# A change to a kernel

A Trainium2 kernel in raw Bass. Each change is traced through the code before it is run; then its result is given, and at the end why.

## The inputs

The reference program's inputs, by name, type and shape:

~~~text
x: float32 [64, 64, 128]
ctx_1024: float32 [64, 64, 128]
g_xattn: float32 [1]
g_ffn: float32 [1]
L0_xattn_ln1_g: float32 [128]
L0_xattn_ln1_b: float32 [128]
L0_xattn_ln2_g: float32 [128]
L0_xattn_ln2_b: float32 [128]
L0_xattn_Wq: float32 [128, 128]
L0_xattn_Wk: float32 [128, 128]
L0_xattn_Wv: float32 [128, 128]
L0_xattn_Wfc: float32 [128, 128]
L0_ffn_Wg: float32 [128, 8]
L0_ffn_Ws1: float32 [128, 256]
L0_ffn_Ws3: float32 [128, 256]
L0_ffn_Ws2: float32 [256, 128]
L0_ffn_We1: float32 [8, 128, 256]
L0_ffn_We3: float32 [8, 128, 256]
L0_ffn_We2: float32 [8, 256, 128]
~~~

## The kernel

This version passes the check below. Parts that the changes do not touch are left out, as marked.

~~~python
from contextlib import ExitStack
import concourse.bass as bass
from concourse import mybir
ALU = mybir.AluOpType
ACT = mybir.ActivationFunctionType
AX_X = mybir.AxisListType.X
F32 = mybir.dt.float32
F32R = mybir.dt.float32r
I32 = mybir.dt.int32
P = 128
EPS = 1e-5
def gated_attention_and_experts(nc, x, ctx_in, g_xattn, g_ffn, ln1_g, ln1_b, ln2_g, ln2_b,
                                wq, wk, wv, wfc, wg, ws1, ws3, ws2, we1, we3, we2, out, w_dram):
    B, L, D = x.shape
    E, _, F = we1.shape
    HEADS = 16
    HD = D // HEADS
    SCALE = float(HD) ** -0.5
    NT = B * L // P
    HG = HEADS // 2
    CG = HG * HD
    NE = E + 1
    FH = F // P
    CH = 4
    NC = NT // CH
    CT = CH * P
    UP = 2 * F
    EW = UP + FH * D
    WALL = NE * EW
    WSL = 2 * P
    SPLITS = WALL // WSL
    WS_FROM = NT - 1 - SPLITS
    T = B * L
# ... lines 34 to 48 stand in the diff
    assert B % 2 == 0 and L == 64 and D == P and WALL % WSL == 0 and 0 < WS_FROM < 6 and T % ROWS == 0 and NT == 32
# ... lines 50 to 63 stand in the diff
        xT_hi = sb("xT_hi", [P, NC, CT], F32R)
        xT_lo = sb("xT_lo", [P, NC, CT], F32R)
        wq_sb = sb("wq_sb", [P, D])
        wk_sb = sb("wk_sb", [P, D])
# ... lines 68 to 74 left out
        ident = sb("ident", [P, P])
        head_ab = sb("head_ab", [P, 2, HG])
        head_mask = sb("head_mask", [P, HG])
        stats = sb("stats", [P, 2, 6])
        mv = sb("mv", [P, 2, 2, 2])
# ... lines 80 to 82 left out
        rstd_b = sb("rstd_b", [P, 2, 2])
        scale_in = sb("scale_in", [P, 2, 2])
        minus_half = sb("minus_half", [P, 2])
        eps = sb("eps", [P, 2])
        norm = sb("norm", [P, 2, 2, D])
# ... lines 88 to 100 left out
        mv2 = sb("mv2", [P, 2, 2])
        xT_f32 = sb("xT_f32", [P, 2, D])
        order = sb("order", [P, E])
        top1 = sb("top1", [P, NT])
# ... lines 105 to 111 stand in the diff
        place = sb("place", [P, E * GT])
        carry = sb("carry", [P, NG + 1, E])
# ... lines 114 to 147 stand in the diff
        p_x2_turn = ps[:, 6, 0:D]
        p_x2_late = ps[:, 7, 0:D]
        p_q = ps[:, 1, 0:P]
        p_v = ps[:, 1, 256:256 + 2 * CG].rearrange("p (a h d) -> p a h d", a=2, d=HD)
# ... lines 152 to 157 left out
        p_totals = ps[:, 7, 2 * D + 64:2 * D + 64 + E]
        p_logit = ps[:, 7, 2 * D:2 * D + NT * E].rearrange("p (t e) -> p t e", e=E)
        x_in = [sem(f"x_in{i}") for i in range(4)]
        c_in = [sem(f"c_in{i}") for i in range(4)]
# ... lines 162 to 203 left out
        xn2_turned = sem("xn2_turned")
        xT_lo_ready = sem("xT_lo_ready")
        w_hi_ready = sem("w_hi_ready")
        w_split = sem("w_split")
        logits_ready = sem("logits_ready")
        gate_exp = sem("gate_exp")
        route = sem("route")
        g_ready = sem("g_ready")
# ... lines 212 to 218 stand in the diff
        rows_zero = sem("rows_zero")
        tables_ready = sem("tables_ready")
        table_step = sem("table_step")
# ... lines 222 to 225 left out
        slots_ready = sem("slots_ready")
        scattered = sem("scattered")
        wbuf_in = [sem(f"wbuf{i}_in") for i in range(WBUF)]
        xrows_in = [sem(f"xrows{i}_in") for i in range(XBUF)]
        rows_turned = sem("rows_turned")
        rows_hi = sem("rows_hi")
        rows_lo = sem("rows_lo")
        low_done = sem("low_done")
        yT_ready = sem("yT_ready")
# ... lines 235 to 240 stand in the diff
        block = stack.enter_context(nc.Block())
        FIRST, LAST = -3, NT + 5
# ... lines 243 to 253 left out
        def within(i):
            return not isinstance(i, int) or 0 <= i < NT
        def reused(i, n=2):
# ... lines 257 to 266 stand in the diff
        def w_down(n, low, f):
# ... lines 268 to 274 stand in the diff
        def splits(t):
            return not isinstance(t, int) or WS_FROM <= t < WS_FROM + SPLITS
# ... lines 277 to 295 stand in the diff
                    sp.wait_ge(w_in, 64)
            blocks = xs.rearrange("(n p r) d -> n p (r d)", p=P, r=ZROWS)
            def load_slice(j):
                if j >= RING:
                    sp.wait_ge(w_split, j - RING + 1)
                e, part = divmod(j, 3)
                if part < 2:
                    src = ((we1, we3)[part][e] if e < E else (ws1, ws3)[part])
                    to = w_raw[:, j % RING, :]
                else:
                    src = (we2[e] if e < E else ws2).rearrange("(h f) d -> f h d", f=P)
# ... lines 307 to 351 stand in the diff
                sp.dma_start(ot[:, o, :], x_sb[:, o, :]).then_inc(out_done, 16)
            sp.wait_ge(out_done, 16 * NC)
        @block.gpsimd
        def _(pool):
            pool.memset(ident[:, :], 0.0).then_inc(ident_zero, 1)
# ... lines 357 to 364 left out
            pool.affine_select(out=head_ab[:, :, :], in_=head_ab[:, :, :], compare_op=ALU.is_ge, fill=0.0,
                               base=HD - 1, pattern=[[CG, 2], [HD, HG]], channel_multiplier=-1).then_inc(mask_step, 1)
            pool.wait_ge(mask_step, 3)
            pool.tensor_tensor(head_mask[:, :], head_ab[:, 0, :], head_ab[:, 1, :], ALU.add).then_inc(mask_ready, 1)
            pool.wait_ge(mask_ready, 1)
            pool.iota(order[:, :], [[-1, E]], base=E, channel_multiplier=0,
                      allow_small_or_imprecise_dtypes=True).then_inc(consts_ready, 1)
            pool.memset(minus_half[:, :], -0.5)
            pool.memset(eps[:, :], EPS).then_inc(scale_step, 1)
# ... lines 374 to 385 stand in the diff
                                   pattern=[[-1, P]], channel_multiplier=1)
                pool.affine_select(out=earlier[:, :, :], in_=earlier[:, :, :], compare_op=ALU.is_ge, fill=0.0, base=-1,
                                   pattern=[[1, E], [-1, E]], channel_multiplier=0)
                for n, t in begins.items():
# ... lines 390 to 398 stand in the diff
                    pool.wait_ge(rows_zero, 16 * (XALL // (P * ZROWS)))
                for k in range(2):
                    pool.indirect_dma_start(out=xs, out_offset=bass.IndirectOffsetOnAxis(pos[:, k, i:i + 1], 0),
                                            in_=c_sb[:, i, :], in_offset=None).then_inc(scattered, 16)
            def variance_late(i, b):
                pool.wait_ge(aggr2_done, i + 1)
                pool.tensor_tensor(var_b_eps[:, 1:2], mv2[:, b, 1:2], eps[:, 0:1], ALU.add).then_inc(var2_done, 1)
# ... lines 406 to 411 left out
            def step(t, b):
# ... lines 413 to 460 left out
                if splits(t):
                    pool.wait_ge(w_hi_ready, t - WS_FROM + 1)
                    s = w_slice(t)
                    pool.tensor_tensor(w_lo[:, s], w_raw[:, (t - WS_FROM) % RING, :], w_hi[:, s].bitcast(F32),
                                       ALU.subtract).then_inc(w_split, 1)
                i = t - 3
                if isinstance(t, int) and t >= NT and within(i):
                    variance_late(i, m)
# ... lines 469 to 504 stand in the diff
                act.dma_start(t[:, :], src).then_inc(w_in, 16)
            for k, src in enumerate((ln1_g, ln1_b, ln2_g, ln2_b)):
# ... lines 507 to 512 left out
            def gate_exponentials(g):
                t0, t1 = GROUPS[g]
                if g > 0:
                    act.wait_ge(pos_ready, g)
                act.wait_ge(logits_ready, t1)
                act.activation(by_tile(gate_tmp[:, 0, 0:(t1 - t0) * E]), p_logit[:, t0:t1, :], ACT.Exp,
                               scale=-1.0).then_inc(gate_exp, 1)
# ... lines 520 to 587 left out
            def silu(n):
                for f in range(FH):
                    act.wait_ge(g_ready, n * FH + f + 1)
                    if n > 0:
                        act.wait_ge(h_done, (n - 1) * FH + f + 1)
                    else:
                        act.wait_ge(o_ready, NT)
                    act.activation(act_g[:, f, :], ps[:, up_bank(f, 0), :], ACT.Silu).then_inc(silu_done, 1)
            def high(n):
                for f in range(FH):
                    act.wait_ge(h_done, n * FH + f + 1)
                    if n >= 2:
# ... lines 600 to 607 stand in the diff
                if n >= 2:
                    act.wait_ge(y_turned, n - 1)
                act.activation(yT[:, n % 2, :], ps[:, 4 + n % 2, :], ACT.Copy).then_inc(yT_ready, 1)
            def unit(n):
# ... lines 612 to 626 stand in the diff
            dve.wait_ge(v_static, 1)
# ... lines 628 to 630 left out
            def then(instruction):
                count[0] += 1
                instruction.then_inc(route, 1)
                dve.wait_ge(route, count[0])
            def routing(g, part):
# ... lines 636 to 649 left out
                if part == 0:
                    if g == 0:
                        then(dve.tensor_scalar(gate3[:, :], gate[:, 1:2], 1.0 / 3.0, None, ALU.mult))
                        dve.wait_ge(tables_ready, 1)
                        dve.wait_ge(consts_ready, 2)
                    dve.wait_ge(gate_exp, g + 1)
                    then(dve.tensor_scalar(gt, gt, 1.0, None, ALU.add))
                    then(dve.reciprocal(gt, gt))
                    then(dve.tensor_reduce(top1[:, tiles], gt, AX_X, ALU.max))
# ... lines 659 to 664 stand in the diff
                    pick(gt2, top2[:, tiles], pick2)
                if part == 4:
# ... lines 667 to 673 left out
            def places(g):
                t0, t1 = GROUPS[g]
                tiles, m = slice(t0, t1), t1 - t0
                pick1, pick2, key = (by_tile(gate_tmp[:, k, 0:m * E]) for k in (2, 3, 4))
                at = place[:, 0:E * m].rearrange("p (e t) -> p e t", e=E)
                dve.wait_ge(ranked, g + 1)
                then(dve.tensor_tensor(at, p_rank[:, 0:E * m].rearrange("p (e t) -> p e t", e=E),
                                       region[:, :].unsqueeze(2).broadcast_to([P, E, m]), ALU.add))
                at = place[:, 0:E * m].rearrange("p (e t) -> p t e", e=E)
                then(dve.tensor_tensor(key, at, pick1, ALU.mult))
                then(dve.tensor_reduce(rank[:, tiles], key, AX_X, ALU.add))
                dve.tensor_copy(pos[:, 0, tiles], rank[:, tiles])
                then(dve.tensor_tensor(key, at, pick2, ALU.mult))
                then(dve.tensor_reduce(share[:, tiles], key, AX_X, ALU.add))
                dve.tensor_copy(pos[:, 1, tiles], share[:, tiles]).then_inc(pos_ready, 1)
            def shares():
# ... lines 690 to 722 stand in the diff
            def step(t, b):
                m = 1 - b
                for g, last in enumerate(COUNT_STEP):
# ... lines 726 to 753 left out
                if within(i):
                    dve.bn_stats(stats2[:, :], x_sb[:, i, :]).then_inc(stats2_done, 1)
                i = t + 3
                if within(i):
                    for k in range(4):
# ... lines 759 to 765 stand in the diff
                i = t - 4
                if within(i):
                    if within(t + 2):
# ... lines 769 to 781 stand in the diff
                                             op0=ALU.mult, op1=ALU.add).then_inc(x2_ready, 1)
# ... lines 783 to 800 left out
                if within(i):
# ... lines 802 to 804 left out
                    for s in range(2):
                        r = slice(L * s, L * s + L)
                        last = dve.tensor_tensor(
# ... lines 808 to 810 left out
                    last.then_inc(attn_ready, 1)
            def hidden(n):
                for f in range(FH):
# ... lines 814 to 879 stand in the diff
            combine()
        @block.tensor
        def _(pe):
            pe.wait_ge(consts_ready, 1)
            pe.wait_ge(w_in, 64)
            def count_before(g):
                t0, t1 = GROUPS[g]
                m = (t1 - t0) * E
                pe.wait_ge(counted, g + 1)
                pe.matmul(p_rank[:, 0:m], not_before[:, :], chosen[:, 0:m], start=True, stop=False)
                pe.matmul(p_rank[:, 0:m], ones[:, :], so_far[:, 0:m], start=False, stop=False)
                pe.matmul(p_rank[:, 0:m].rearrange("p (e t) -> p e t", e=E), ones[:, :],
                          carry[:, g, :].unsqueeze(2).broadcast_to([P, E, t1 - t0]), start=False,
                          stop=True).then_inc(ranked, 1)
            def step(t, b):
# ... lines 895 to 914 left out
                if within(t):
                    for g in range(2):
                        for s in range(2):
                            c = slice(CG * g, CG * g + CG)
                            o = slice(L * s, L * s + L)
                            last = pe.matmul(ps[o, 2 + g, :], qT[c, b, o],
                                             k_mask[c, b, s, :, :].rearrange("p h k -> p (h k)"), start=True, stop=True)
                    last.then_inc(s_ready, 1)
                if within(t - 3) or within(t - 6):
                    pe.wait_ge(x2_ready, min(t - 2, NT) if isinstance(t, int) else t - 2)
# ... lines 925 to 930 stand in the diff
                if within(i):
# ... lines 932 to 970 left out
                if within(i):
                    pe.wait_ge(xn2_ready, i + 1)
                    if not within(t + 1) and reused(i, 1):
# ... lines 974 to 980 stand in the diff
                    pe.wait_ge(probT_done, i * 2 + 2)
                    if reused(i, 1):
                        pe.wait_ge(attn_ready, i)
                    for hp in range(NHP):
                        last = pe.matmul(p_o[:, hp, :, :].rearrange("p b v -> p (b v)"), probT[:, m, hp, :],
                                         v_mov[:, m, hp, :, :].rearrange("p b v -> p (b v)"), start=True, stop=True)
                    last.then_inc(o_ready, 1)
            def up_half(n, f):
                c = x_chunk(n)
                for which, done in ((1, u_ready), (0, g_ready)):
                    if n > 0:
                        pe.wait_ge(h_done if which else silu_done, (n - 1) * FH + f + 1)
                    o = ps[:, up_bank(f, which), :]
                    pe.matmul(o, w_up(n, False, which, f), xT_hi[:, c, :], start=True, stop=False)
# ... lines 995 to 1014 stand in the diff
                    hi = h_hi[:, m, f, :]
                    pe.matmul(o, w_down(n, False, f), hi, start=f == 0, stop=False)
                    pe.matmul(o, w_down(n, True, f), hi, start=False, stop=False)
# ... lines 1018 to 1031 stand in the diff
                if n == 0:
                    pe.wait_ge(xT_f32_ready, NT - 3)
                else:
                    pe.wait_ge(y_taken, n)
                for k in range(CH):
                    last = pe.transpose(ps[:, 6, k * P:(k + 1) * P], yT[:, n % 2, k * P:(k + 1) * P], ident[:, :])
                last.then_inc(y_turned, 1)
            def first():
                pe.wait_ge(xT_f32_ready, NT - 4)
                up_half(0, 1)
            def unit(n):
                if n == TAIL_UNIT + 1:
# ... lines 1044 to 1051 stand in the diff
                down(n)
                if n >= TURN_FROM:
                    turn_sums(n - 1)
            attention_steps(step, first, unit)
            expert_units(unit)
            turn_sums(UNITS - 1)
_INS = ['x', 'ctx_1024', 'g_xattn', 'g_ffn', 'L0_xattn_ln1_g', 'L0_xattn_ln1_b', 'L0_xattn_ln2_g', 'L0_xattn_ln2_b',
        'L0_xattn_Wq', 'L0_xattn_Wk', 'L0_xattn_Wv', 'L0_xattn_Wfc', 'L0_ffn_Wg', 'L0_ffn_Ws1', 'L0_ffn_Ws3',
        'L0_ffn_Ws2', 'L0_ffn_We1', 'L0_ffn_We3', 'L0_ffn_We2']
_OUTS = [((64, 64, 128), 'float32')]
# ... lines 1062 to 1078 left out
    got = tuple(r.results[0][f"out_{i}_dram"] for i in range(len(_OUTS)))
    return got[0]
~~~

## The check

Each version is built for the chip and then run in the instruction-level simulator with its race detector on. The run must end, and the outputs must be finite and agree with the reference within bounds. A version can fail by a data race, a semaphore race, a deadlock, NaN or inf, wrong values, a read of memory that it has not written, or a refusal by the build. The simulator fills memory that was never written with NaN and refuses most reads of bytes that still belong to an earlier tile.

## Change 1, to the kernel above

~~~diff
--- before.py
+++ after.py
@@ -34,15 +34,19 @@
     ROWS = CT
     SLOTS = (2 * T + E * (ROWS - 1)) // ROWS
     JMAX = T // ROWS
-    XROWS = (E - 1) * T + SLOTS * ROWS
-    ZROWS = 16
+    DYN = SLOTS - E
+    XROWS = (E - 1) * T + (DYN + 1) * ROWS
+    XW = D + 2
+    ZROWS = 8
+    YROWS = 2 * T + P * ZROWS
     XALL = -(-XROWS // (P * ZROWS)) * P * ZROWS
     WBUF = 3
     RING = 6
     XBUF = 4
     SHARED = NC
+    BEFORE = 6
     UNITS = SHARED + SLOTS
-    GROUPS = [(0, 16), (16, 24), (24, 32)]
+    GROUPS = [(0, 8), (8, 16), (16, 24), (24, 28), (28, 32)]
     NG = len(GROUPS)
     VW = 2 * HD + 2
     NHP = HEADS // 2
@@ -50,14 +54,15 @@
     xt = x.rearrange("(t b) l d -> (b l) t d", b=2)
     ct = ctx_in.rearrange("(t b) l d -> (b l) t d", b=2)
     ot = out.rearrange("(t b) l d -> (b l) t d", b=2)
-    xs = nc.dram_tensor("expert_rows", (XALL, D), F32).ap()
+    xs = nc.dram_tensor("expert_rows", (XALL, XW), F32).ap()
+    ys = nc.dram_tensor("token_sums", (YROWS, D), F32).ap()
     with ExitStack() as stack:
         def sb(name, shape, dt=F32):
             return stack.enter_context(nc.sbuf_tensor(name, shape, dt))
         def sem(name):
             return stack.enter_context(nc.semaphore(name))
         x_sb = sb("x_sb", [P, NT, D])
-        c_sb = sb("c_sb", [P, NT, D])
+        c_sb = sb("c_sb", [P, NT, XW])
         w_raw = sb("w_raw", [P, RING, WSL])
         w_hi = sb("w_hi", [P, WALL], F32R)
         w_lo = sb("w_lo", [P, WALL], F32R)
@@ -105,7 +110,7 @@
         top2 = sb("top2", [P, NT])
         rank = sb("rank", [P, NT])
         share = sb("share", [P, NT])
-        GT = 16
+        GT = max(z - a for a, z in GROUPS)
         gate_tmp = sb("gate_tmp", [P, 5, GT * E])
         chosen = sb("chosen", [P, E * GT])
         so_far = sb("so_far", [P, E * GT])
@@ -114,34 +119,38 @@
         pos = sb("pos", [P, 2, NT], I32)
         ones = sb("ones", [P, P])
         not_before = sb("not_before", [P, P])
-        begins = {n: sb(f"begins{n}", [P, E * n]) for n in (8, 16)}
+        zeros = sb("zeros", [P, ZROWS * XW])
+        begins = {n: sb(f"begins{n}", [P, E * n]) for n in (4, 8)}
         region = sb("region", [P, E])
-        steps512 = sb("steps512", [P, JMAX])
+        steps512 = sb("steps512", [P, JMAX - 1])
         earlier = sb("earlier", [P, E, E])
-        slot_id = sb("slot_id", [P, SLOTS])
-        slot_less = sb("slot_less", [P, SLOTS])
-        cmp_j = sb("cmp_j", [P, E, JMAX])
+        slot_id = sb("slot_id", [P, DYN])
+        slot_less = sb("slot_less", [P, DYN])
+        cmp_j = sb("cmp_j", [P, E, JMAX - 1])
         cmp_e = sb("cmp_e", [P, E, E])
-        cmp_s = sb("cmp_s", [P, SLOTS, E])
+        cmp_s = sb("cmp_s", [P, DYN, E])
         n_slots = sb("n_slots", [P, E])
         slot_from = sb("slot_from", [P, E])
-        slot_e = sb("slot_e", [P, SLOTS])
-        slot_c = sb("slot_c", [P, SLOTS])
-        slot_w = sb("slot_w", [P, SLOTS], I32)
-        slot_row = sb("slot_row", [P, SLOTS], I32)
+        slot_e = sb("slot_e", [P, DYN])
+        slot_c = sb("slot_c", [P, DYN])
+        slot_at = sb("slot_at", [P, DYN])
+        slot_w = sb("slot_w", [P, DYN], I32)
+        slot_row = sb("slot_row", [P, DYN], I32)
+        second = sb("second", [P, 2, CH])
+        y_at = sb("y_at", [P, SLOTS, CH], I32)
         wbuf_hi = sb("wbuf_hi", [P, WBUF, EW], F32R)
         wbuf_lo = sb("wbuf_lo", [P, WBUF, EW], F32R)
         h = prob[:, :, :, :].rearrange("p b h k -> p (b h k)")[:, 0:FH * CT].rearrange("p (f q) -> p f q", f=FH)
         yrows = prob[:, :, :, :].rearrange("p b h k -> p (b h k)")[:, FH * CT:2 * FH * CT].rearrange("p (m q) -> p m q", m=2)
         act_g = probT[:, :, :, :].rearrange("p b h q -> p (b h q)")[:, 0:FH * CT].rearrange("p (f q) -> p f q", f=FH)
         yT = k_mask[:, :, :, :, :].rearrange("p b s h k -> p (b s h k)")[:, 0:2 * CT].rearrange("p (m q) -> p m q", m=2)
-        xrows = c_sb[:, 0:XBUF * CH, :].rearrange("p (m k) d -> p m (k d)", m=XBUF)
+        xrows = c_sb[:, 0:XBUF * CH, :].rearrange("p (m k) d -> p m k d", m=XBUF)
+        got1 = c_sb[:, :, :].rearrange("p t d -> p (t d)")[:, 0:NT * D].rearrange("p (t d) -> p t d", d=D)
         got2 = xT_lo[:, :, :].bitcast(F32).rearrange("p c (k d) -> p (c k) d", d=D)
         h_hi = sb("h_hi", [P, 2, FH, CT], F32R)
         h_lo = sb("h_lo", [P, 2, FH, CT], F32R)
         def by_tile(v):
             return v.rearrange("p (t e) -> p t e", e=E)
-        zeros = h_lo[:, :, :, :].bitcast(F32).rearrange("p m f q -> p (m f q)")
         ps = stack.enter_context(nc.psum_tensor("ps", [P, 8, 512], F32))
         p_in = ps[:, 0, 0:2 * D].rearrange("p (a d) -> p a d", a=2)
         p_x2 = ps[:, 0, 2 * D:3 * D]
@@ -212,7 +221,6 @@
         u_ready = sem("u_ready")
         h_done = sem("h_done")
         h_hi_done = sem("h_hi_done")
-        h_lo_done = sem("h_lo_done")
         y_ready = sem("y_ready")
         silu_done = sem("silu_done")
         zeros_set = sem("zeros_set")
@@ -235,6 +243,9 @@
         y_turned = sem("y_turned")
         y_taken = sem("y_taken")
         ys_stored = [sem(f"ys{i}_stored") for i in range(2)]
+        second_found = sem("second_found")
+        scaled = sem("scaled")
+        shares_ready = sem("shares_ready")
         got = [sem(f"got{c}") for c in range(NC)]
         first_added = sem("first_added")
         result_ready = sem("result_ready")
@@ -257,10 +268,16 @@
             return not isinstance(i, int) or i >= n
         def up_bank(f, which):
             return 2 * (1 - f) + which
+        def slot_of(n):
+            return n - BEFORE if BEFORE <= n < BEFORE + SLOTS else None
+        def chunk_of(n):
+            return n if n < BEFORE else n - SLOTS
         def w_of(n, low):
-            if n < SHARED:
-                return (w_lo if low else w_hi)[:, E * EW:NE * EW]
-            return (wbuf_lo if low else wbuf_hi)[:, (n - SHARED) % WBUF, :]
+            s = slot_of(n)
+            if s is not None and s >= E:
+                return (wbuf_lo if low else wbuf_hi)[:, (s - E) % WBUF, :]
+            e = E if s is None else s
+            return (w_lo if low else w_hi)[:, e * EW:(e + 1) * EW]
         def w_up(n, low, which, f):
             at = which * F + f * P
             return w_of(n, low)[:, at:at + P]
@@ -268,7 +285,7 @@
             at = UP + f * D
             return w_of(n, low)[:, at:at + D]
         def x_chunk(n):
-            return n if n < SHARED else (n - SHARED) % 2
+            return chunk_of(n) if slot_of(n) is None else slot_of(n) % 2
         def xT_tile(t, i):
             flat = t[:, :, :].rearrange("p c t -> p (c t)")
             return flat[:, i * P:(i + 1) * P] if isinstance(i, int) else flat[:, bass.ts(i, P)]
@@ -277,19 +294,24 @@
         def w_slice(t):
             t = t - WS_FROM
             return slice(t * WSL, (t + 1) * WSL) if isinstance(t, int) else bass.ts(t, WSL)
-        GATE_STEP = [22, 30, None]
-        COUNT_STEP = [24, 32, None]
-        RANK_STEP = [25, 33, None]
+        GATE_STEP = [14, 22, 30, 34, None]
+        COUNT_STEP = [16, 24, 32, 36, None]
+        RANK_STEP = [17, 25, 33, 37, None]
         TAIL_UNIT = 4
         TURN_FROM = 1
         SLOT_AHEAD = 2
+        def scatter_tiles(t):
+            if 18 <= t < NT:
+                return range(t - 18, t - 17)
+            return {NT: [14], NT + 1: [15], NT + 2: [16, 17], NT + 3: [18, 19], NT + 4: [20, 21],
+                    NT + 5: [22, 23]}.get(t, [])
         def x2_bank(t):
             return p_x2 if t <= NT else p_x2_turn if t == NT + 1 else p_x2_late
         IN_FROM = [0, 4, 8, 20]
         @block.sync
         def _(sp):
             for k, (i0, i1) in enumerate(zip(IN_FROM, IN_FROM[1:] + [NT])):
-                sp.dma_start(c_sb[:, i0:i1, :], ct[:, i0:i1, :]).then_inc(c_in[k], 16)
+                sp.dma_start(c_sb[:, i0:i1, 0:D], ct[:, i0:i1, :]).then_inc(c_in[k], 16)
                 sp.dma_start(x_sb[:, i0:i1, :], xt[:, i0:i1, :]).then_inc(x_in[k], 16)
                 if k == 0:
                     sp.wait_ge(small_in, 16 * 7)
@@ -307,45 +329,49 @@
                     to = w_raw[:, j % RING, :].rearrange("p (h d) -> p h d", h=FH)
                 sp.dma_start(to, src).then_inc(w_slice_in[j % RING], 16)
             def clear_rows(n):
-                sp.dma_start(blocks[n], zeros).then_inc(rows_zero, 16)
+                sp.dma_start(blocks[n], zeros[:, :]).then_inc(rows_zero, 16)
             for j in range(SPLITS):
                 load_slice(j)
                 if j == RING - 1:
-                    sp.wait_ge(zeros_set, 1)
-                    for n in range(RING):
-                        clear_rows(n)
-                if RING <= j < XALL // (P * ZROWS):
-                    clear_rows(j)
-            def rows_of(table, s):
-                at = sp.value_load(slot_row[0:1, s:s + 1], min_val=0, max_val=XROWS - ROWS)
-                return table[bass.ds(at, ROWS), :].rearrange("(p r) d -> p (r d)", p=P)
+                    sp.wait_ge(zeros_set, 2)
+                if j >= RING:
+                    for n in range(4 * (j - RING), 4 * (j - RING) + 4):
+                        if n < XALL // (P * ZROWS):
+                            clear_rows(n)
             def load_rows(s):
+                at = s * T if s < E else sp.value_load(slot_row[0:1, s - E:s - E + 1], min_val=0, max_val=XROWS - ROWS)
                 if s >= XBUF:
-                    sp.wait_ge(rows_turned, s - XBUF + 1)
-                sp.dma_start(xrows[:, s % XBUF, :], rows_of(xs, s)).then_inc(xrows_in[s % XBUF], 16)
+                    sp.wait_ge(rows_lo, s - XBUF + 1)
+                rows = xs[at:at + ROWS, :] if s < E else xs[bass.ds(at, ROWS), :]
+                sp.dma_start(xrows[:, s % XBUF, :, :].rearrange("p k d -> p (k d)"),
+                             rows.rearrange("(p r) d -> p (r d)", p=P)).then_inc(xrows_in[s % XBUF], 16)
             def load_weights(s):
-                if s >= WBUF:
-                    sp.wait_ge(y_ready, SHARED + s - WBUF + 1)
-                e = sp.value_load(slot_w[0:1, s:s + 1], min_val=0, max_val=(E - 1) * EW)
+                b = (s - E) % WBUF
+                e = sp.value_load(slot_w[0:1, s - E:s - E + 1], min_val=0, max_val=(E - 1) * EW)
+                if s - E >= WBUF:
+                    sp.wait_ge(y_ready, BEFORE + s - WBUF + 1)
                 for to, of in ((wbuf_hi, w_hi), (wbuf_lo, w_lo)):
-                    sp.dma_start(to[:, s % WBUF, :].bitcast(F32),
-                                 of[:, bass.ds(e, EW)].bitcast(F32)).then_inc(wbuf_in[s % WBUF], 16)
-            def store_sums(s):
-                sp.wait_ge(y_taken, SHARED + s + 1)
-                sp.dma_start(rows_of(xs, s), yrows[:, s % 2, :]).then_inc(ys_stored[s % 2], 16)
+                    sp.dma_start(to[:, b, :].bitcast(F32), of[:, bass.ds(e, EW)].bitcast(F32)).then_inc(wbuf_in[b], 16)
+            sp.wait_ge(w_split, SPLITS)
             sp.wait_ge(slots_ready, 1)
-            sp.wait_ge(w_split, SPLITS)
-            for s in range(WBUF):
+            for s in range(E, E + WBUF):
                 load_weights(s)
             sp.wait_ge(scattered, 16 * 2 * NT)
-            for s in range(XBUF):
+            for s in range(XBUF + 2):
                 load_rows(s)
             for s in range(SLOTS):
-                if s + WBUF < SLOTS:
+                if s + XBUF + 2 < SLOTS:
+                    load_rows(s + XBUF + 2)
+                if E + WBUF <= s + WBUF < SLOTS:
                     load_weights(s + WBUF)
-                if s + XBUF < SLOTS:
-                    load_rows(s + XBUF)
-                store_sums(s)
+            for m in range(2):
+                sp.wait_ge(ys_stored[m], 64 * ((SLOTS + 1 - m) // 2))
+            sp.wait_ge(y_ready, UNITS)
+            for c in range(NC):
+                for k, to in enumerate((got1, got2)):
+                    at = k * T + c * CT
+                    sp.dma_start(to[:, c * CH:(c + 1) * CH, :].rearrange("p t d -> p (t d)"),
+                                 ys[at:at + CT, :].rearrange("(p r) d -> p (r d)", p=P)).then_inc(got[c], 16)
             for c in range(NC):
                 o = slice(c * CH, (c + 1) * CH)
                 sp.wait_ge(result_ready, c + 1)
@@ -374,12 +400,17 @@
             pool.wait_ge(scale_step, 1)
             SC = 6
             def tables():
-                pool.memset(zeros, 0.0).then_inc(zeros_set, 1)
+                pool.memset(zeros[:, :], 0.0).then_inc(zeros_set, 1)
+                pool.wait_ge(zeros_set, 1)
+                pool.iota(zeros[:, :].rearrange("p (r d) -> p r d", d=XW)[:, :, D], [[1, ZROWS]], base=T,
+                          channel_multiplier=ZROWS, allow_small_or_imprecise_dtypes=True).then_inc(zeros_set, 1)
+                pool.iota(c_sb[:, :, D].rearrange("p (c k) -> p c k", k=CH), [[CT, NC], [1, CH]], base=0,
+                          channel_multiplier=CH, allow_small_or_imprecise_dtypes=True)
                 pool.memset(ones[:, :], 1.0)
                 pool.memset(not_before[:, :], -1.0)
                 pool.memset(earlier[:, :, :], 1.0)
-                pool.memset(begins[8][:, :], 1.0)
-                pool.memset(begins[16][:, :], 1.0)
+                for b in begins.values():
+                    pool.memset(b[:, :], 1.0)
                 pool.memset(carry[:, 0, :], 0.0).then_inc(table_step, 1)
                 pool.wait_ge(table_step, 1)
                 pool.affine_select(out=not_before[:, :], in_=not_before[:, :], compare_op=ALU.is_ge, fill=0.0, base=0,
@@ -390,9 +421,9 @@
                     pool.memset(t[:, :].rearrange("p (e t) -> p e t", e=E)[:, :, 0:1], 0.0)
                 exact = dict(channel_multiplier=0, allow_small_or_imprecise_dtypes=True)
                 pool.iota(region[:, :], [[T, E]], base=0, **exact)
-                pool.iota(steps512[:, :], [[ROWS, JMAX]], base=0, **exact)
-                pool.iota(slot_id[:, :], [[1, SLOTS]], base=0, **exact)
-                pool.iota(slot_less[:, :], [[1, SLOTS]], base=-JMAX, **exact).then_inc(tables_ready, 1)
+                pool.iota(steps512[:, :], [[ROWS, JMAX - 1]], base=ROWS, **exact)
+                pool.iota(slot_id[:, :], [[1, DYN]], base=0, **exact)
+                pool.iota(slot_less[:, :], [[1, DYN]], base=1 - JMAX, **exact).then_inc(tables_ready, 1)
             def scatter(i):
                 pool.wait_ge(pos_ready, 1 + [i < z for _, z in GROUPS].index(True))
                 if i == 0:
@@ -469,36 +500,26 @@
                     scale_late(i, m)
                 if t == 0:
                     tables()
-                if 26 <= t < 38 and t - 26 < 12:
-                    scatter(t - 26)
-            def low(n):
-                for f in range(FH):
-                    pool.wait_ge(h_hi_done, n * FH + f + 1)
-                    pool.tensor_tensor(h_lo[:, n % 2, f, :], h[:, f, :], h_hi[:, n % 2, f, :].bitcast(F32),
-                                       ALU.subtract).then_inc(h_lo_done, 1)
+                for i in scatter_tiles(t):
+                    scatter(i)
+            def scatter_sums(n):
+                s = slot_of(n)
+                pool.wait_ge(y_taken, n + 1)
+                for k in range(CH):
+                    pool.indirect_dma_start(out=ys, out_offset=bass.IndirectOffsetOnAxis(y_at[:, s, k:k + 1], 0),
+                                            in_=yrows[:, s % 2, k * D:(k + 1) * D], in_offset=None).then_inc(
+                                                ys_stored[s % 2], 16)
             def unit(n):
-                if n == 0:
-                    for i in range(12, 16):
+                if n == TAIL_UNIT:
+                    for i in range(24, 28):
                         scatter(i)
-                if n == 1:
-                    for i in range(16, 24):
+                if n == TAIL_UNIT + 1:
+                    for i in range(28, 32):
                         scatter(i)
-                if n == TAIL_UNIT:
-                    for i in range(24, 32):
-                        scatter(i)
-                if SHARED <= n + 1 < UNITS:
-                    low(n + 1)
-            def gather():
-                for m in range(2):
-                    pool.wait_ge(ys_stored[m], 16 * ((SLOTS + 1 - m) // 2))
-                for i in range(NT):
-                    for k, to in enumerate((c_sb, got2)):
-                        pool.indirect_dma_start(out=to[:, i, :], out_offset=None, in_=xs,
-                                                in_offset=bass.IndirectOffsetOnAxis(pos[:, k, i:i + 1], 0)).then_inc(
-                                                    got[i // CH], 16)
+                if n >= TURN_FROM and slot_of(n - 1) is not None:
+                    scatter_sums(n - 1)
             attention_steps(step, lambda: None, unit)
             expert_units(unit)
-            gather()
         @block.scalar
         def _(act):
             for t, src in ((wq_sb, wq), (wk_sb, wk), (wv_sb, wv), (wfc_sb, wfc)):
@@ -600,8 +621,8 @@
                         act.wait_ge(y_ready, n - 1)
                     act.activation(h_hi[:, n % 2, f, :], h[:, f, :], ACT.Copy).then_inc(h_hi_done, 1)
             def high_rows(n):
-                act.wait_ge(rows_turned, n - SHARED + 1)
-                act.wait_ge(g_ready, (x_chunk(n) + 1 if n < SHARED + 2 else n - 1) * FH)
+                act.wait_ge(rows_turned, slot_of(n) + 1)
+                act.wait_ge(g_ready, (x_chunk(n) + 1 if slot_of(n) < 2 else n - 1) * FH)
                 act.activation(xT_hi[:, x_chunk(n), :], ps[:, 7, :], ACT.Copy).then_inc(rows_hi, 1)
             def take_sums(n):
                 act.wait_ge(y_ready, n + 1)
@@ -612,15 +633,24 @@
                 if n == 0:
                     high(0)
                 if n == TAIL_UNIT:
-                    gate_exponentials(2)
+                    gate_exponentials(NG - 1)
                 if n + 1 < UNITS:
                     silu(n + 1)
-                    if SHARED <= n + SLOT_AHEAD < UNITS:
+                    if slot_of(n + SLOT_AHEAD) is not None:
                         high_rows(n + SLOT_AHEAD)
                     high(n + 1)
                 take_sums(n)
+            def scale_sums():
+                for c in range(NC):
+                    act.wait_ge(got[c], 16 * 2)
+                    if c == 0:
+                        act.wait_ge(shares_ready, 1)
+                    for i in range(c * CH, (c + 1) * CH):
+                        last = act.activation(got1[:, i, :], got1[:, i, :], ACT.Copy, scale=top1[:, i:i + 1])
+                    last.then_inc(scaled, 1)
             attention_steps(step, lambda: silu(0), unit)
             expert_units(unit)
+            scale_sums()
         @block.vector
         def _(dve):
             dve.memset(v_mov[:, :, :, :, :], 0.0).then_inc(v_static, 1)
@@ -659,6 +689,7 @@
                 if part == 1:
                     pick(gt, top1[:, tiles], pick1)
                 if part == 2:
+                    dve.tensor_scalar(c_sb[:, tiles, D + 1], rank[:, tiles], -1.0, float(E + 1), ALU.mult, ALU.add)
                     then(dve.scalar_tensor_tensor(out=gt2, in0=pick1, scalar=-4.0, in1=gt, op0=ALU.mult, op1=ALU.add))
                     then(dve.tensor_reduce(top2[:, tiles], gt2, AX_X, ALU.max))
                 if part == 3:
@@ -690,33 +721,33 @@
                 then(dve.tensor_tensor(share[:, :], top1[:, :], top2[:, :], ALU.add))
                 then(dve.reciprocal(share[:, :], share[:, :]))
                 then(dve.tensor_scalar(share[:, :], share[:, :], gate3[:, 0:1], None, ALU.mult))
-                then(dve.tensor_tensor(top1[:, :], top1[:, :], share[:, :], ALU.mult))
-                then(dve.tensor_tensor(top2[:, :], top2[:, :], share[:, :], ALU.mult))
+                dve.tensor_tensor(top1[:, :], top1[:, :], share[:, :], ALU.mult)
+                dve.tensor_tensor(top2[:, :], top2[:, :], share[:, :], ALU.mult).then_inc(shares_ready, 1)
             def slot_table():
                 def over(v, shape, axis):
                     return v.unsqueeze(axis).broadcast_to(shape)
                 dve.wait_ge(totals_ready, 1)
-                then(dve.tensor_tensor(cmp_j[:, :, :], over(p_totals, [P, E, JMAX], 2),
-                                       over(steps512[:, :], [P, E, JMAX], 1), ALU.is_gt))
+                then(dve.tensor_tensor(cmp_j[:, :, :], over(p_totals, [P, E, JMAX - 1], 2),
+                                       over(steps512[:, :], [P, E, JMAX - 1], 1), ALU.is_gt))
                 then(dve.tensor_reduce(n_slots[:, :], cmp_j[:, :, :], AX_X, ALU.add))
                 then(dve.tensor_tensor(cmp_e[:, :, :], earlier[:, :, :], over(n_slots[:, :], [P, E, E], 1), ALU.mult))
                 then(dve.tensor_reduce(slot_from[:, :], cmp_e[:, :, :], AX_X, ALU.add))
-                start = over(slot_from[:, :], [P, SLOTS, E], 1)
-                then(dve.tensor_tensor(cmp_s[:, :, :], over(slot_id[:, :], [P, SLOTS, E], 2), start, ALU.is_ge))
+                start = over(slot_from[:, :], [P, DYN, E], 1)
+                then(dve.tensor_tensor(cmp_s[:, :, :], over(slot_id[:, :], [P, DYN, E], 2), start, ALU.is_ge))
                 then(dve.tensor_reduce(slot_e[:, :], cmp_s[:, :, :], AX_X, ALU.add))
                 then(dve.tensor_tensor(cmp_s[:, :, :], cmp_s[:, :, :], start, ALU.mult))
                 then(dve.tensor_reduce(slot_c[:, :], cmp_s[:, :, :], AX_X, ALU.max))
                 then(dve.tensor_scalar(slot_w[:, :], slot_e[:, :], -1.0, float(EW), ALU.add, ALU.mult))
-                then(dve.scalar_tensor_tensor(out=slot_e[:, :], in0=slot_e[:, :], scalar=float(JMAX),
+                then(dve.scalar_tensor_tensor(out=slot_at[:, :], in0=slot_e[:, :], scalar=float(JMAX),
                                               in1=slot_less[:, :], op0=ALU.mult, op1=ALU.add))
-                then(dve.tensor_tensor(slot_e[:, :], slot_e[:, :], slot_c[:, :], ALU.subtract))
-                dve.tensor_scalar(slot_row[:, :], slot_e[:, :], float(ROWS), None, ALU.mult).then_inc(slots_ready, 1)
+                then(dve.tensor_tensor(slot_at[:, :], slot_at[:, :], slot_c[:, :], ALU.subtract))
+                dve.tensor_scalar(slot_row[:, :], slot_at[:, :], float(ROWS), None, ALU.mult).then_inc(slots_ready, 1)
             def normalise(i, b):
                 if within(i):
                     dve.wait_ge(scale_ready, i + 1)
                     if reused(i):
                         dve.wait_ge(norm_turned, i - 1)
-                    dve.tensor_scalar(norm[:, b, 0, :], c_sb[:, i, :], mv[:, b, 0, 0:1], scale_in[:, b, 0:1],
+                    dve.tensor_scalar(norm[:, b, 0, :], c_sb[:, i, 0:D], mv[:, b, 0, 0:1], scale_in[:, b, 0:1],
                                       ALU.subtract, ALU.mult)
                     dve.tensor_scalar(norm[:, b, 1, :], x_sb[:, i, :], mv[:, b, 1, 0:1], scale_in[:, b, 1:2],
                                       ALU.subtract, ALU.mult).then_inc(norm_ready, 1)
@@ -759,7 +790,7 @@
                         if isinstance(i, int) and i == IN_FROM[k]:
                             dve.wait_ge(c_in[k], 16)
                             dve.wait_ge(x_in[k], 16)
-                    dve.bn_stats(stats[:, 0, :], c_sb[:, i, :])
+                    dve.bn_stats(stats[:, 0, :], c_sb[:, i, 0:D])
                     dve.bn_stats(stats[:, 1, :], x_sb[:, i, :]).then_inc(stats_done, 1)
                 if not norm_first:
                     normalise(t + 2, b)
@@ -769,13 +800,14 @@
                         dve.wait_ge(scale_ready, t + 3)
                     else:
                         dve.wait_ge(tail_step, i - (NT - 6) + 1)
-                    dve.tensor_scalar(c_sb[:, i, :], x_sb[:, i, :], mv2[:, b, 0:1], rstd_b[:, b, 1:2], ALU.subtract,
+                    dve.tensor_scalar(c_sb[:, i, 0:D], x_sb[:, i, :], mv2[:, b, 0:1], rstd_b[:, b, 1:2], ALU.subtract,
                                       ALU.mult).then_inc(xn2_ready, 1)
                 i = t - 2
                 if within(i):
                     dve.wait_ge(fc_ready, i + 1)
-                    if t in RANK_STEP:
-                        places(RANK_STEP.index(t))
+                if t in RANK_STEP:
+                    places(RANK_STEP.index(t))
+                if within(i):
                     if isinstance(i, int) and i == 0:
                         dve.wait_ge(gate_ready, 1)
                     dve.scalar_tensor_tensor(out=x_sb[:, i, :], in0=p_out, scalar=gate[:, 0:1], in1=x_sb[:, i, :],
@@ -814,66 +846,68 @@
                     dve.wait_ge(u_ready, n * FH + f + 1)
                     dve.wait_ge(silu_done, n * FH + f + 1)
                     if n > 0:
-                        if n - 1 < SHARED:
-                            dve.wait_ge(low_done, (n - 1) * FH + f + 1)
-                        else:
-                            dve.wait_ge(h_lo_done, (n - 1 - SHARED) * FH + f + 1)
+                        dve.wait_ge(low_done, (n - 1) * FH + f + 1)
                     dve.tensor_tensor(h[:, f, :], ps[:, up_bank(f, 1), :], act_g[:, f, :], ALU.mult).then_inc(h_done, 1)
-                if n < SHARED:
-                    for f in range(FH):
-                        dve.wait_ge(h_hi_done, n * FH + f + 1)
-                        if n >= 2:
-                            dve.wait_ge(y_ready, n - 1)
-                        elif n == 0:
-                            dve.wait_ge(rows_zero, 16 * (XALL // (P * ZROWS)))
-                        dve.tensor_tensor(h_lo[:, n % 2, f, :], h[:, f, :], h_hi[:, n % 2, f, :].bitcast(F32),
-                                          ALU.subtract).then_inc(low_done, 1)
+                for f in range(FH):
+                    dve.wait_ge(h_hi_done, n * FH + f + 1)
+                    if n >= 2:
+                        dve.wait_ge(y_ready, n - 1)
+                    dve.tensor_tensor(h_lo[:, n % 2, f, :], h[:, f, :], h_hi[:, n % 2, f, :].bitcast(F32),
+                                      ALU.subtract).then_inc(low_done, 1)
             def low_rows(n):
-                dve.wait_ge(rows_hi, n - SHARED + 1)
+                s = slot_of(n)
+                dve.wait_ge(xrows_in[s % XBUF], 16 * (s // XBUF + 1))
+                if s >= 2:
+                    dve.wait_ge(rows_lo, s - 1)
+                dve.tensor_scalar(second[:, s % 2, :], xrows[:, s % XBUF, :, D + 1],
+                                  float(s + 1) if s < E else slot_e[:, s - E:s - E + 1], float(T),
+                                  ALU.not_equal, ALU.mult).then_inc(second_found, 1)
+                dve.wait_ge(rows_hi, s + 1)
                 c = x_chunk(n)
-                dve.tensor_tensor(xT_lo[:, c, :], ps[:, 7, :], xT_hi[:, c, :].bitcast(F32),
-                                  ALU.subtract).then_inc(rows_lo, 1)
+                dve.tensor_tensor(xT_lo[:, c, :], ps[:, 7, :], xT_hi[:, c, :].bitcast(F32), ALU.subtract)
+                dve.wait_ge(second_found, s + 1)
+                dve.tensor_tensor(y_at[:, s, :], second[:, s % 2, :], xrows[:, s % XBUF, :, D],
+                                  ALU.add).then_inc(rows_lo, 1)
             def add_sums(n):
                 dve.wait_ge(y_turned, n + 1)
-                if n < SHARED:
-                    o = slice(n * CH, (n + 1) * CH)
-                    to = x_sb[:, o, :].rearrange("p t d -> p (t d)")
+                s = slot_of(n)
+                if s is None:
+                    c = chunk_of(n)
+                    to = x_sb[:, c * CH:(c + 1) * CH, :].rearrange("p t d -> p (t d)")
                     dve.scalar_tensor_tensor(out=to, in0=ps[:, 6, :], scalar=gate3[:, 0:1], in1=to, op0=ALU.mult,
                                              op1=ALU.add).then_inc(y_taken, 1)
                 else:
-                    m = (n - SHARED) % 2
-                    if n - SHARED >= 2:
-                        dve.wait_ge(ys_stored[m], 16 * ((n - SHARED) // 2))
-                    dve.tensor_copy(yrows[:, m, :], ps[:, 6, :]).then_inc(y_taken, 1)
+                    if s >= 2:
+                        dve.wait_ge(ys_stored[s % 2], 64 * (s // 2))
+                    dve.tensor_copy(yrows[:, s % 2, :], ps[:, 6, :]).then_inc(y_taken, 1)
             def unit(n):
                 if n == TAIL_UNIT:
                     for part in range(5):
-                        routing(2, part)
+                        routing(NG - 1, part)
                 if n == TAIL_UNIT + 1:
-                    places(2)
+                    places(NG - 1)
                     slot_table()
-                if n == SHARED:
+                if n == BEFORE:
                     shares()
+                if slot_of(n + SLOT_AHEAD) is not None:
+                    low_rows(n + SLOT_AHEAD)
                 if n + 1 < UNITS:
-                    if SHARED <= n + SLOT_AHEAD < UNITS:
-                        low_rows(n + SLOT_AHEAD)
                     hidden(n + 1)
                 if n >= TURN_FROM:
                     add_sums(n - 1)
             def combine():
                 for c in range(NC):
-                    dve.wait_ge(got[c], 16 * 2 * CH)
+                    dve.wait_ge(got[c], 16 * 2)
                     if c == 0:
-                        dve.wait_ge(y_taken, SHARED)
+                        dve.wait_ge(y_taken, UNITS)
                     for i in range(c * CH, (c + 1) * CH):
-                        last = dve.scalar_tensor_tensor(out=x_sb[:, i, :], in0=c_sb[:, i, :], scalar=top1[:, i:i + 1],
+                        last = dve.scalar_tensor_tensor(out=x_sb[:, i, :], in0=got2[:, i, :], scalar=top2[:, i:i + 1],
                                                         in1=x_sb[:, i, :], op0=ALU.mult, op1=ALU.add)
                     last.then_inc(first_added, 1)
                     dve.wait_ge(first_added, c + 1)
-                    for i in range(c * CH, (c + 1) * CH):
-                        last = dve.scalar_tensor_tensor(out=x_sb[:, i, :], in0=got2[:, i, :], scalar=top2[:, i:i + 1],
-                                                        in1=x_sb[:, i, :], op0=ALU.mult, op1=ALU.add)
-                    last.then_inc(result_ready, 1)
+                    dve.wait_ge(scaled, c + 1)
+                    o = slice(c * CH, (c + 1) * CH)
+                    dve.tensor_tensor(x_sb[:, o, :], x_sb[:, o, :], got1[:, o, :], ALU.add).then_inc(result_ready, 1)
             attention_steps(step, lambda: hidden(0), unit)
             expert_units(unit)
             add_sums(UNITS - 1)
@@ -925,6 +959,8 @@
                 i = t - 6
                 if within(i):
                     pe.wait_ge(xT_f32_ready, i + 1)
+                    if t > NT and t in GATE_STEP:
+                        pe.wait_ge(gate_exp, GATE_STEP.index(t) + 1)
                     pe.matmul(p_logit[:, i, :], xT_f32[:, b, :], wg_raw[:, :], start=True,
                               stop=True).then_inc(logits_ready, 1)
                 i = t + 1
@@ -974,7 +1010,7 @@
                         pe.wait_ge(xT_f32_ready, i)
                     if isinstance(t, int) and t == NT + 1:
                         pe.wait_ge(attn_ready, NT)
-                    pe.transpose(x2_bank(t), c_sb[:, i, :], ident[:, :]).then_inc(xn2_turned, 1)
+                    pe.transpose(x2_bank(t), c_sb[:, i, 0:D], ident[:, :]).then_inc(xn2_turned, 1)
                 i = t - 1
                 if within(i):
                     pe.wait_ge(v_out, i + 1)
@@ -995,20 +1031,19 @@
                     pe.matmul(o, w_up(n, False, which, f), xT_lo[:, c, :], start=False, stop=False)
                     pe.matmul(o, w_up(n, True, which, f), xT_hi[:, c, :], start=False, stop=True).then_inc(done, 1)
             def up(n):
-                if n < SHARED:
-                    pe.wait_ge(xT_lo_ready, (n + 1) * CH)
+                s = slot_of(n)
+                if s is None:
+                    pe.wait_ge(xT_lo_ready, (chunk_of(n) + 1) * CH)
                 else:
-                    pe.wait_ge(rows_lo, n - SHARED + 1)
-                    pe.wait_ge(wbuf_in[(n - SHARED) % WBUF], 32 * ((n - SHARED) // WBUF + 1))
+                    pe.wait_ge(rows_lo, s + 1)
+                    if s >= E:
+                        pe.wait_ge(wbuf_in[(s - E) % WBUF], 32 * ((s - E) // WBUF + 1))
                 for f in range(FH):
                     up_half(n, f)
             def down(n):
                 m = n % 2
                 for f in range(FH):
-                    if n < SHARED:
-                        pe.wait_ge(low_done, n * FH + f + 1)
-                    else:
-                        pe.wait_ge(h_lo_done, (n - SHARED) * FH + f + 1)
+                    pe.wait_ge(low_done, n * FH + f + 1)
                     if f == 0 and n >= 2:
                         pe.wait_ge(yT_ready, n - 1)
                     o = ps[:, 4 + m, :]
@@ -1018,14 +1053,14 @@
                     last = pe.matmul(o, w_down(n, False, f), h_lo[:, m, f, :], start=False, stop=f == FH - 1)
                 last.then_inc(y_ready, 1)
             def turn_rows(n):
-                s = n - SHARED
+                s = slot_of(n)
                 pe.wait_ge(xrows_in[s % XBUF], 16 * (s // XBUF + 1))
                 if s > 0:
                     pe.wait_ge(rows_lo, s)
                 else:
                     pe.wait_ge(slots_ready, 1)
                 for k in range(CH):
-                    last = pe.transpose(ps[:, 7, k * P:(k + 1) * P], xrows[:, s % XBUF, k * D:(k + 1) * D], ident[:, :])
+                    last = pe.transpose(ps[:, 7, k * P:(k + 1) * P], xrows[:, s % XBUF, k, 0:D], ident[:, :])
                 last.then_inc(rows_turned, 1)
             def turn_sums(n):
                 pe.wait_ge(yT_ready, n + 1)
@@ -1044,8 +1079,8 @@
                     pe.wait_ge(gate_exp, NG)
                     pe.wait_ge(counted, NG)
                     pe.matmul(p_totals, ones[:, :], carry[:, NG, :], start=True, stop=True).then_inc(totals_ready, 1)
-                    count_before(2)
-                if SHARED <= n + SLOT_AHEAD < UNITS:
+                    count_before(NG - 1)
+                if slot_of(n + SLOT_AHEAD) is not None:
                     turn_rows(n + SLOT_AHEAD)
                 if n + 1 < UNITS:
                     up(n + 1)
~~~

### Trace

1. The diff, in order.
- Constants: `DYN`, `XROWS`, `XW = D + 2`, `ZROWS = 8`, `YROWS`, `BEFORE = 6`, five `GROUPS`. DRAM `xs` widens and `ys` is new.
- SBUF: `c_sb` becomes `[P, NT, XW]`; `zeros` gets its own buffer; the slot tables shrink to `DYN`; `slot_at`, `second`, `y_at` and `got1` are added.
- Semaphores: `h_lo_done` goes; `second_found`, `scaled` and `shares_ready` come.
- Helpers: `slot_of`, `chunk_of`, `w_of`, `x_chunk`, the step lists, `scatter_tiles`.
- sync: clearing rows, loading rows and weights, reading `ys` back.
- gpsimd: tables, scatters, `scatter_sums`; `low` and `gather` go.
- scalar: `high_rows`, `scale_sums`.
- vector: column `D + 1`, `slot_table`, `low_rows`, `add_sums`, order inside `unit`, `combine`.
- tensor: a `gate_exp` wait, `up`, `down`, `turn_rows`, `unit`.

2. Numbers. B*L = 4096 = T and NT = 32. `divmod(j, 3)` and WSL = 256 fit F = 256, FH = 2, EW = 768. `0 < WS_FROM < 6` with SPLITS = 3*NE gives E = 8, SPLITS = 27, WS_FROM = 4. Then SLOTS = 12280 // 512 = 23, JMAX = 8, DYN = 15, XROWS = 28672 + 16*512 = 36864, XALL = 36 blocks of 1024 rows. NC = 8, UNITS = 31, NG = 5.

3. Is the slot table still right with chunk 0 of each expert static? `steps512` has base ROWS, so `n_slots` counts the chunks after the first. The row is (8*slot_e + id - 7 - slot_c)*512; for expert 7 (slot_e = 8) the first dynamic slot is chunk 57, which is 7*8 + 1. The largest is 71*512 = 36352 = XROWS - ROWS. It fits `max_val`, and the sum of `n_slots` stays at or below 15.

4. Are the zeroed blocks all written before scatters? `clear_rows` runs n = 4*(j-6) to +3, for j from 6 on, and reaches n = 35 at j = 14. `pool.wait_ge(rows_zero, 16 * (XALL // (P * ZROWS)))` then wants 576 = 36*16. The counts match. `zeros_set` gets its second increment from the iota, and `sp.wait_ge(zeros_set, 2)` closes it.

5. Who writes columns D and D+1 of `c_sb`? Column D comes from the Pool iota in `tables()`. Column D+1 comes from `dve.tensor_scalar(c_sb[:, tiles, D + 1], rank[:, tiles], ...)` in part 2. The body of `pick` is left out; with `order` equal to E - e, the value is e1 + 1 if `rank` holds the pick. The scatter waits `pos_ready`, which DVE raises later in its queue.

6. Do the step lists agree? Group 0: logits of tiles 0 to 7 by t = 13, gate at 14, count 16, places 17, scatter of tile 0 at 18. Group 1: places at 25, tile 8 at t = 26. Group 2: places at 33, tiles 16 and 17 at t = 34. Group 3: places at 37, tiles 24 to 27 in Pool `unit(4)`. For group 4 every step is `None`, so it lives only in the units. On ACT the lines that use GATE_STEP, and on DVE the body of the loop over COUNT_STEP, are left out.

7. Group 4, engine by engine:
- ACT `unit(4)`: `gate_exponentials(NG - 1)`.
- DVE `unit(4)`: `routing(NG - 1, part)` for five parts.
- PE `unit(5)`: `if n == TAIL_UNIT + 1:` leads to `count_before(NG - 1)`, which raises `ranked` to 5.
- DVE `unit(5)`: `places(NG - 1)` waits `ranked` at 5 and raises `pos_ready` to 5; then `slot_table()` raises `slots_ready`.
- Pool `unit(5)`: `scatter(i)` for 28 to 31, waiting `pos_ready` at 5.

8. When is slot 0 first wanted? `slot_of(n)` is n - 6 from n = 6. PE `unit(n)` runs `if slot_of(n + SLOT_AHEAD) is not None: turn_rows(n + SLOT_AHEAD)` with SLOT_AHEAD = 2. At n = 3, slot_of(5) is None. At n = 4, slot_of(6) = 0, so `turn_rows(6)` runs in unit 4. Before the change the test was `SHARED <= n + SLOT_AHEAD` with SHARED = 8, so this first happened in unit 6, after the group tail in unit 5.

9. What does `turn_rows(6)` wait for? `pe.wait_ge(xrows_in[s % XBUF], 16 * (s // XBUF + 1))` is `xrows_in[0]` at 16, then `slots_ready` at 1. `xrows_in[0]` is raised only by `load_rows`. On SP that follows `sp.wait_ge(slots_ready, 1)`, three `load_weights`, and `sp.wait_ge(scattered, 16 * 2 * NT)` = 1024.

10. Can those be met while PE stands in unit 4? `slots_ready` is raised only at the end of `slot_table()`, DVE unit 5, behind `places(4)`, which waits `ranked` at 5. That comes from PE `unit(5)`. PE executes its queue in order and stands before it. `totals_ready` too is raised only by PE at n == 5. Full `scattered` also needs tiles 28 to 31. The circle is closed: PE unit 4 waits `xrows_in[0]`, SP waits `slots_ready`, DVE unit 5 waits PE unit 5.

11. Does DVE itself reach unit 5? In its `unit(4)`, after routing, `low_rows(6)` starts with `dve.wait_ge(xrows_in[s % XBUF], 16 * (s // XBUF + 1))`, also slot 0. So DVE stops in unit 4 too, ahead of `places(4)`. This is a second circle, through DVE and SP alone.

12. Could some printed line break it? The static slots need no table for their address, but SP still issues the dynamic weight loads first, and `scattered` demands all 32 tiles. `attention_steps` and `expert_units` are left out; whatever steps they choose, unit 4 of an engine would have to follow unit 5 for the waits to be met, and the counts such as `y_ready` at n + 1 presuppose ascending units.

13. Remaining places, briefly. `scatter_sums` sends padding rows to 2T + (row mod 1024). Slots s and s-2 are ordered by `dve.wait_ge(ys_stored[s % 2], 64 * (s // 2))`. Slots s and s-1 are not; two neighbouring last chunks of equal parity would write the same dump rows of `ys`. The Trainium skill's DMA page says DMAs on one queue are not ordered in completion, so this is a possible DRAM race, dependent on the data, but only from slot 1 on.

14. `got1` overlays `xrows`; its loads follow `sp.wait_ge(y_ready, UNITS)`, behind `rows_lo` in `up`. `got2` overlays `xT_lo`, with the same closing line. `scale_sums` waits `shares_ready` and `got[c]`, and `combine` waits `scaled`. SBUF growth is about a few KiB and the total cannot be formed from the printed lines.

15. Weighing: the circle of steps 8 to 11 holds on every schedule and is met in unit 4, before any `ys` scatter. The dump-row race is only possible and lies later. The forecast is that the run stops with PE and DVE waiting on `xrows_in[0]`, SP on `slots_ready`.

Verdict before the run: it deadlocks (chance of passing: 4 in 100).

### Result

The version deadlocked.

~~~text
DeadlockException: Deadlock detected!
simulate(): machine quiescent with 8 timeline(s) still parked — deadlock:
  Core 0: SP waits for DVE, DVE waits for SP.
  Core 0: SP is stuck at I-150 (TensorLoad, kernel.py:350): slots_ready (Sem176) is 0 and must be >= 1. DVE I-5057 (TensorScalarPtr, kernel.py:744) would add 1, but comes 30 instructions after I-5000, where DVE is stuck.
  Core 0: DVE is stuck at I-5000 (TensorScalarPtr, kernel.py:862): xrows0_in (Sem181) is 0 and must be >= 16. SP I-201 (DMACopy, kernel.py:346) would add 16, but comes 21 instructions after I-150, where SP is stuck; 5 more instructions would add to it.
  Core 0: PE is stuck at I-7556 (EventSemaphore, just before kernel.py:1063): xrows0_in (Sem181) is 0 and must be >= 16. SP I-201 (DMACopy, kernel.py:346) would add 16, but comes 21 instructions after I-150, where SP is stuck; 5 more instructions would add to it.
  Core 0: PL is stuck at I-1787 (RegisterMove, just before kernel.py:432): pos_ready (Sem174) is 4 and must be >= 5. DVE I-5033 (TensorCopy, kernel.py:719) would add 1, but comes 18 instructions after I-5000, where DVE is stuck.
  Core 0: ACT is stuck at I-3143 (EventSemaphore, just before kernel.py:616): g_ready (Sem162) is 10 and must be >= 11. PE I-7569 (Matmult, kernel.py:1032) would add 1, but comes 11 instructions after I-7556, where PE is stuck; 51 more instructions would add to it.
~~~

## Trying a fix

Steps 8 to 11 found it: `xrows0_in` and `slots_ready` stay 0 because `BEFORE = 6` less `SLOT_AHEAD = 2` wants slot 0 in unit 4, before the tail in unit 5. One more shared unit first supplies the order; `BEFORE = 8` would leave the last slot's sums unscattered.

~~~diff
--- before.py
+++ after.py
@@ -45,5 +45,5 @@
     XBUF = 4
     SHARED = NC
-    BEFORE = 6
+    BEFORE = 7
     UNITS = SHARED + SLOTS
     GROUPS = [(0, 8), (8, 16), (16, 24), (24, 28), (28, 32)]
~~~

Slot 0 is first wanted in unit 5, behind `count_before`, `places` and `slot_table`, so SP and Pool can advance. The last slot becomes unit 29 and unit 30 scatters it; chunk 7 runs last. Every other use of `BEFORE` is relative. The main risk is the race of step 13, on the padding rows of `ys` between neighbouring slots, now reachable; left-out lines weigh less. Chance of passing: 62 in 100.

The patched version failed with a data race.

~~~text
RaceCondition: Single-core race (core 0)
WRITE(token_sums) without proper synchronization with prior op WRITE(token_sums) that updates ys0_stored to 400, but this WRITE only waited on ys0_stored >= 384. Both are SDMA packets (numbered per (queue, engine) ring, over the whole run, in the order their producers registered them): prior is packet #112 on SWDGE queue 0 (qPoolDynamic) engine 13; current is packet #116 on SWDGE queue 0 (qPoolDynamic) engine 13: same ring (engine 13), but no packet from #112 up to (not including) #116 carries DMB or WB, and a bit on the later packet itself orders nothing before it. Remedy: DMB or WB on the ea [cut]
[cut]
~~~

### A second try, on top of the first

The deadlock is gone, and the race that step 13 held possible now shows. `ys0_stored` at 400 is 384 + 16: six even slots have stored 64 each, and the prior write is the first scatter of slot 12. The current packet, #116, is four later than #112; with one packet per scatter on that ring it is likely the first scatter of slot 13. It knows only 384, which `add_sums` awaited for slot 12. Padding rows of two experts' last chunks with equal parity go to the same dump rows, and one ring does not order two writes. Change 1's `scatter_sums` omitted that order. A repair must await the neighbouring slot's whole count before scattering: for slot 13, 64 * 7 = 448. One wait covers every pair of neighbours without enlarging `ys`.

~~~diff
--- before.py
+++ after.py
@@ -506,4 +506,6 @@
                 s = slot_of(n)
                 pool.wait_ge(y_taken, n + 1)
+                if s > 0:
+                    pool.wait_ge(ys_stored[(s - 1) % 2], 64 * ((s + 1) // 2))
                 for k in range(CH):
                     pool.indirect_dma_start(out=ys, out_offset=bass.IndirectOffsetOnAxis(y_at[:, s, k:k + 1], 0),
~~~

Slot s now starts after all four scatters of slot s - 1, and by the chain after every older one. The counts fit: slot 1 waits for 64, slot 12 for 384 on the odd semaphore. Pool has issued all of them beforehand, so no circle arises, and the next increments follow the wait. Within a slot the rows differ. What remains is a later fault hidden so far, such as in `combine` or the read-back. Chance of passing: 80 in 100.

The patched version passed the check.

The run confirms both cures together in the simulator; the first one alone was seen only to end the deadlock, and the patched version was not run on a chip. The order is real, not a quieted check. The message names `token_sums` and no rows; that these are the padding rows follows from the code, since every real row of `ys` is written once. The read-back takes only rows below 2T, so the race could not by itself have changed `out`. The wait gives up the overlap of neighbouring slots' scatters, also where their rows differ, and one more shared unit stands before the slots. Separate dump rows for each slot, with a larger `YROWS`, would be another place to mend, so the "must" of the second try is too strong: the wait is needed only while neighbouring slots share dump rows.

## Why change 1 failed

An engine runs its queue in order, so no engine may meet a wait for slot 0 ahead of its own share of the work that the slot needs. The rule comes from the code and the message. In the kernel before the change, `SHARED` was 8, so slot 0 was first turned in unit 6, behind `slot_table()` in unit 5; that made `SLOT_AHEAD = 2` safe. A chip would hang too (not run): the Trainium skill's page on debugging hangs names unsatisfiable semaphore waits as a cause.

The second fault has its own rule: two DMAs that may write the same bytes of `ys` need to be ordered, as by a wait on the earlier one's full completion count between them. Reuse of a `yrows` buffer orders slots of one parity and leaves neighbours free.

The trace in hindsight. The forecast was right. Steps 8 to 11 decided it; step 11 names the very pair in the message, and step 10's circle through PE is equally closed.

In step 2, "gives E = 8, SPLITS = 27" does not follow from the assert alone, which also admits E = 9, SPLITS = 30, WS_FROM = 1. E = 8 follows once `p_logit` is counted, since 2*D + NT*E must stay within 512. The value itself is right.

Step 12 rested on left-out lines; the message settles where ACT stands: it needs `g_ready` 11 = 5*2 + 1, so it is in `silu(5)`, called from its unit 4.

Step 13's dump-row race was hidden behind the deadlock. The run of the first try reached it on `token_sums`, and the patched version orders neighbouring slots and passes.

To carry over. When a change brings forward the unit in which data is first consumed, find the unit in which each engine issues the producers of that data, and check that no engine must pass the new wait before its own share of that production.
